# A change to a kernel

A Trainium2 kernel in raw Bass for eight cores. Each change is traced through the code before it is run; then its result is given, and at the end why.

## The inputs

From the reference program:

~~~python
kernel_name = 'mk_seq_postln_d1_jaxref_r8_698a29'
_drawn_inputs = setup_inputs
def setup_inputs(seed: int=0):
    np.random.seed(seed)
    _w = jnp.asarray
    def _L0_attn_setup():
        import jax, jax.numpy as jnp
        import numpy as np
        B, L = (4, 256)
        D_MODEL, D_INNER, D_STATE, DT_RANK, D_CONV = (128, 256, 16, 64, 4)
        key = jax.random.key(seed)
        ks = jax.random.split(key, 10)
        s = lambda k, shape, sc: jax.random.normal(k, shape, dtype=jnp.float32) * sc
        return {'x': s(ks[0], (B, L, D_MODEL), 1.0), 'W_in': s(ks[1], (2 * D_INNER, D_MODEL), D_MODEL ** (-0.5)), 'conv_w': s(ks[2], (D_INNER, D_CONV), D_CONV ** (-0.5)), 'conv_b': s(ks[3], (D_INNER,), 0.02), 'A_log': jnp.log(jnp.arange(1, D_STATE + 1, dtype=jnp.float32)), 'D': jnp.ones((D_INNER,), dtype=jnp.float32), 'W_x': s(ks[4], (DT_RANK + 2 * D_STATE, D_INNER), D_INNER ** (-0.5)), 'W_dt': s(ks[5], (D_INNER, DT_RANK), DT_RANK ** (-0.5)), 'b_dt': s(ks[6], (D_INNER,), 0.02) - 4.0, 'W_out': s(ks[7], (D_MODEL, D_INNER), D_INNER ** (-0.5))}
    _L0_attn_in = _L0_attn_setup()
    def _L0_ffn_setup():
        import jax, jax.numpy as jnp
        import numpy as np
        E = 8
        K = 2
        D = 128
        P = 512
        key = jax.random.key(seed)
        ks = jax.random.split(key, 8)
        s = lambda fan_in: 1.0 / np.sqrt(fan_in)
        x = jax.random.normal(ks[0], (2, 256, D), dtype=jnp.float32)
        W1 = jax.random.normal(ks[1], (E, D, P), dtype=jnp.float32) * s(D)
        b1 = jax.random.normal(ks[2], (E, P), dtype=jnp.float32) * 0.01
        W2 = jax.random.normal(ks[3], (E, P, D), dtype=jnp.float32) * s(P)
        b2 = jax.random.normal(ks[4], (E, D), dtype=jnp.float32) * 0.01
        Wr = jax.random.normal(ks[5], (D, E), dtype=jnp.float32) * s(D)
        br = jax.random.normal(ks[6], (E,), dtype=jnp.float32) * 0.01
        return {'x': x, 'W1': W1, 'b1': b1, 'W2': W2, 'b2': b2, 'Wr': Wr, 'br': br}
    _L0_ffn_in = _L0_ffn_setup()
    _d = {'L0_attn_x': _L0_attn_in['x'], 'L0_attn_W_in': _L0_attn_in['W_in'], 'L0_attn_conv_w': _L0_attn_in['conv_w'], 'L0_attn_conv_b': _L0_attn_in['conv_b'], 'L0_attn_A_log': _L0_attn_in['A_log'], 'L0_attn_D': _L0_attn_in['D'], 'L0_attn_W_x': _L0_attn_in['W_x'], 'L0_attn_W_dt': _L0_attn_in['W_dt'], 'L0_attn_b_dt': _L0_attn_in['b_dt'], 'L0_attn_W_out': _L0_attn_in['W_out'], 'L0_ffn_W1': _L0_ffn_in['W1'], 'L0_ffn_b1': _L0_ffn_in['b1'], 'L0_ffn_W2': _L0_ffn_in['W2'], 'L0_ffn_b2': _L0_ffn_in['b2'], 'L0_ffn_Wr': _L0_ffn_in['Wr'], 'L0_ffn_br': _L0_ffn_in['br']}
    _x0 = _d['L0_attn_x']
    _d['L0_attn_x'] = jax.random.normal(jax.random.fold_in(jax.random.key(seed), 1), (4, 1024, 128), dtype=_x0.dtype)
    del _x0
    return _d
def setup_inputs(seed=0):
    import zlib
    import numpy as np
    out = dict(_drawn_inputs(seed))
    spreads = {'L0_attn_D': (1.0, 0.2)}
    factors = {'L0_attn_b_dt': 64.0,
     'L0_ffn_b1': 8.0,
     'L0_ffn_b2': 8.0,
     'L0_attn_W_x': 8.0,
     'L0_attn_W_dt': 8.0,
     'L0_attn_A_log': 8.0}
    for name, (base, spread) in spreads.items():
        noise = np.random.default_rng([zlib.crc32(name.encode()), seed]).standard_normal(out[name].shape)
        drawn = base * np.exp(spread * noise) if base else spread * noise
        out[name] = jnp.asarray(drawn.astype(out[name].dtype))
    for name, factor in factors.items():
        out[name] = (out[name] * factor).astype(out[name].dtype)
    return out
~~~

## The kernel

This version passes the check below. Parts that the changes do not touch are left out, as marked.

~~~python
from contextlib import ExitStack
import numpy as np
import concourse.bass as bass
from concourse import mybir
F32 = mybir.dt.float32
F32R = mybir.dt.float32r
U8 = mybir.dt.uint8
ALU = mybir.AluOpType
ACT = mybir.ActivationFunctionType
AX_X = mybir.AxisListType.X
CORES = 8
P = 128
EPS = 1e-5
# ... lines 14 to 27 stand in the diff
    TC = HALF // CHUNKS
    NT = TC // P
    TAPS = 4
    assert DM == P and DH == 2 and RK == 64 and NS == 16 and NE == 8 and NC == 4 and HALF == 512 and TILES == 4
    widths = [("conv_w", DH * TAPS), ("conv_b", DH), ("d", DH), ("b1", NE * NC), ("b2", NE), ("wr", NE), ("br", NE),
              ("alog", NS), ("flag", 1)]
    at, col = {}, 0
    for name, width in widths:
        at[name] = slice(col, col + width)
        col += width
    NV = col
    NP = NS // 2
    PAIRS = CHUNKS * NP
    EF_RING, ABAR_RING, RING = 7, 6, 2
# ... lines 42 to 46 left out
    PAIR = 2 * DH * ROW
# ... lines 48 to 54 left out
    def sb(name, shape, dt=F32, scope=ctx):
        return scope.enter_context(nc.sbuf_tensor(name, shape, dt))
    def ps(name, shape):
        return ctx.enter_context(nc.psum_tensor(name, shape, F32))
    def sem(name):
        return ctx.enter_context(nc.semaphore(name))
    with ctx:
        mats = sb("mats", [P, 2 * DH + 2, P])
        wx, wout, ident, later_t = mats[:, 0:DH], mats[:, DH:2 * DH], mats[:, 2 * DH], mats[:, 2 * DH + 1]
        ones = sb("ones", [P, P])
        select = sb("select", [P, 2 * NS], F32R)
        w_in = sb("w_in", [P, 2 * DI])
        wdt = sb("wdt", [RK + 1, DI])
        vec = sb("vec", [P, NV])
        conv_w = vec[:, at["conv_w"]].rearrange("p (h k) -> p h k", h=DH)
        conv_b, d_skip, b1, b2, wr, br, alog, flag = (
            vec[:, at[n]] for n in ("conv_b", "d", "b1", "b2", "wr", "br", "alog", "flag"))
        a_exp, a_neg = sb("a_exp", [P, NS]), sb("a_neg", [P, NS])
        wr_hi, wr_lo = sb("wr_hi", [P, NE], F32R), sb("wr_lo", [P, NE], F32R)
        w1_hi, w1_lo = sb("w1_hi", [P, NE, PF], F32R), sb("w1_lo", [P, NE, PF], F32R)
        not_first = sb("not_first", [P, NT, NE])
# ... lines 76 to 81 stand in the diff
        b_warm = sb("b_warm", [P, TILES, NS, 2])
        u_w, u_m, dt_m = sb("u_w", [P, TILES, DI]), sb("u_m", [P, DH, HALF]), sb("dt_m", [P, DH, HALF])
        drive = [sb(f"drive{i}", [P, PAIR]) for i in range(RING)]
        h = [sb(f"h{i}", [P, PAIR]) for i in range(RING)]
        hc = [sb(f"hc{i}", [P, 2, DH, TC]) for i in range(RING)]
        carry = sb("carry", [P, NS, DH])
        acc = [sb(f"acc{c}", [P, 2, DH, TC]) for c in range(CHUNKS)]
        gated_y, skip = sb("gated_y", [P, DH, TC]), sb("skip", [P, DH, HALF])
        x1 = sb("x1", [P, TILES, DM])
# ... lines 91 to 103 left out
        w2 = sb("w2", [P, NE, NC, DM], scope=before_ctx)
# ... lines 105 to 108 left out
        w2_lo = sb("w2_lo", [P, NE, NC, DM], F32R)
# ... lines 110 to 112 left out
        ef = [e[:, 0:TILES * DI].rearrange("p (c d) -> p c d", c=TILES) for e in ef_room]
        w1_raw = hidden[:].rearrange("p a b -> p (a b)").rearrange("p (e f) -> p e f", e=NE)
        weight_flat = weight[:].rearrange("p e t -> p (e t)")
        xs_w = weight_flat[:, 0:DH * HALF].rearrange("p (h t) -> p h t", h=DH)
        dt_w = weight_flat[:, DH * HALF:2 * DH * HALF].rearrange("p (c d) -> p c d", c=TILES)
        abar_flat = abar[:].rearrange("p n r -> p (n r)")
# ... lines 119 to 126 stand in the diff
        b_copies = [weight_flat[:, i * 2 * TC:(i + 1) * 2 * TC] for i in range(len(POOL_DRIVES))]
        drive_rooms = [*drive, *ef_room[0:4]]
        DRIVE_ROOM = [n % RING for n in range(NP)] + [0, 1, 2, 3, 4, 5, 0, 1]
        drive_of = [drive_rooms[i][:] for i in DRIVE_ROOM]
        def unpadded(flat):
            return flat[:, 0:2 * DH * TC].rearrange("p (s h t) -> p s h t", s=2, h=DH)
# ... lines 133 to 137 left out
        dt_late = h[0][:, 0:DI]
        warmup = ef_room[0][:]
        LAST_IN_W2_ROOM = (10, 11, 12, 13)
        w2_hi = [w[:, 0:2 * PF].rearrange("p (e c d) -> p e c d", e=2, c=NC) for w in w2_hi_room[0:NE // 2]]
        hidden_hi = hidden_hi_room[:, 0:EXPERTS_HELD, 0:NC * TC].rearrange("p e (c t) -> p e c t", c=NC)
        hidden_of, hidden_lo = (ring[:].rearrange("p (e c) t -> p e c t", c=NC) for ring in (hidden, hidden_lo_ring))
        A, B, C = ps("A", [P, 1024]), ps("B", [P, 1024]), ps("C", [P, 1024])
# ... lines 145 to 151 stand in the diff
        b_rows, c_rows = (banks[0], banks[2]), (banks[1], banks[3])
        h0_bank = [banks[6 + i][:, DI:DI + 2 * DH].rearrange("p (h s) -> p s h", s=2) for i in range(2)]
        h0_rows_bank = [banks[6 + i][0:2, 0:DI] for i in range(2)]
        states_bank = banks[6]
        wide, y = banks[4:6], banks[6:8]
        y_of = [y[E % 2] for E in range(NE)] + [(banks[7], banks[1], banks[2], banks[6])[e % 4] for e in range(NE)]
        attn_bank = [(banks[7], banks[0])[c][:, 0:TC] for c in range(CHUNKS)]
        x1t_bank = [(banks[6], banks[1])[c][:, 0:TC] for c in range(CHUNKS)]
        score_bank = [(banks[7], banks[2])[c][:, 0:NT * NE] for c in range(CHUNKS)]
# ... lines 161 to 173 stand in the diff
        v_w_ready, v_m_ready, xst_ready = sem("v_w_ready"), sem("v_m_ready"), sem("xst_ready")
        abs_done, exp_done, ln_done, soft_step = (
            [sem(f"{n}_{side}") for side in ("w", "m")] for n in ("abs_done", "exp_done", "ln_done", "soft_step"))
        xst_copied, late_summed = sem("xst_copied"), sem("late_summed")
        dt_w_ready, dt_m_ready, u_w_ready, u_m_ready = sem("dt_w_ready"), sem("dt_m_ready"), sem("u_w_ready"), sem("u_m_ready")
        a_exp_ready, a_ready, later_ready = sem("a_exp_ready"), sem("a_ready"), sem("later_ready")
        e_ready, f_pool, f_dve, h0_ready = sem("e_ready"), sem("f_pool"), sem("f_dve"), sem("h0_ready")
        carry_ready, carried = sem("carry_ready"), sem("carried")
        abar_ready, b_ready, c_ready = sem("abar_ready"), sem("b_ready"), sem("c_ready")
        drive_dve, drive_pool, scan_done, hc_done = sem("drive_dve"), sem("drive_pool"), sem("scan_done"), sem("hc_done")
        heads_cleared, handed_on, hc_summed = sem("heads_cleared"), sem("handed_on"), sem("hc_summed")
        b_spread, b_copied = sem("b_spread"), sem("b_copied")
        acc_added = [sem(f"acc_added{c}") for c in range(CHUNKS)]
        h0_copied, b_warm_cleared = sem("h0_copied"), sem("b_warm_cleared")
        ef_read = sem("ef_read")
        dx_ready, skip_ready, sum_step, gated, attn_ready, res_done = (
            sem("dx_ready"), sem("skip_ready"), sem("sum_step"), sem("gated"), sem("attn_ready"), sem("res_done"))
        ln1_step, ln1_pow, ln1_done = sem("ln1_step"), sem("ln1_pow"), sem("ln1_done")
        ln2_step, ln2_pow, ln2_done = sem("ln2_step"), sem("ln2_pow"), sem("ln2_done")
        x1t_ready, x1t_hi_done, x1t_lo_done = sem("x1t_ready"), sem("x1t_hi_done"), sem("x1t_lo_done")
        score_ready, router_step, router_exp, route_turned, route_copied = (
            sem("score_ready"), sem("router_step"), sem("router_exp"), sem("route_turned"), sem("route_copied"))
        route_stored = sem("route_stored")
        weight_loaded = [sem(f"weight_loaded{i}") for i in range(4)]
        w1_hi_done, w1_split = sem("w1_hi_done"), sem("w1_split")
        w2_hi_done, w2_split = sem("w2_hi_done"), sem("w2_split")
        hidden_hi_act, hidden_hi_dve, hidden_lo_pool, hidden_lo_dve = (
            sem("hidden_hi_act"), sem("hidden_hi_dve"), sem("hidden_lo_pool"), sem("hidden_lo_dve"))
# ... lines 202 to 208 stand in the diff
        LO_ON_POOL = [(e, j) for e, j in HALVES if e < FFN_AHEAD and j == 0]
        LO_ON_DVE = [half for half in HALVES if half not in LO_ON_POOL]
        def half_of(ring, e, j):
            return ring[:, e % (EXPERTS_HELD), j * NC // 2:(j + 1) * NC // 2]
        def hidden_room_free(engine, e, j):
# ... lines 214 to 217 left out
        def hidden_rounded(engine, e, j):
            if (e, j) in HI_ON_ACT:
                engine.wait_ge(hidden_hi_act, HI_ON_ACT.index((e, j)) + 1)
            else:
                engine.wait_ge(hidden_hi_dve, HI_ON_DVE.index((e, j)) + 1)
# ... lines 223 to 243 left out
            return rows(pair)[:, :, :, 1:]
        def f_count(s):
            return 2 + sum(q not in F_ON_DVE for q in range(1, s + 1))
        def for_halves(bank):
            return bank.rearrange("p (s t) -> p s t", s=2).unsqueeze(2).to_broadcast([P, 2, DH, TC])
# ... lines 249 to 262 stand in the diff
                sp.wait_ge(route_stored, 16 * (c + 1))
                for k in range(4):
                    if c > 0:
                        sp.wait_ge(y_taken, NE * (c - 1) + 2 * k + 2)
                    else:
                        sp.wait_ge(drive_pool, len(POOL_DRIVES))
                    sp.dma_start(weight[:, 2 * k:2 * k + 2, :],
                                 route_dram[c, 2 * k:2 * k + 2].partition_broadcast(P)).then_inc(weight_loaded[k], 16)
                if c > 0:
                    sp.wait_ge(ln2_done, c)
                    sp.dma_start(out[(c - 1) * TC:c * TC].rearrange("(t p) c -> p t c", p=P),
                                 x1[:, tiles(c - 1), :]).then_inc(out_stored, 16)
            sp.wait_ge(ln2_done, CHUNKS)
            sp.dma_start(out[(CHUNKS - 1) * TC:].rearrange("(t p) c -> p t c", p=P),
                         x1[:, tiles(CHUNKS - 1), :]).then_inc(out_stored, 16)
            sp.wait_ge(out_stored, 16 * CHUNKS)
        @block.gpsimd
        def _(pool):
            pool.memset(not_first[:], 1.0).then_inc(pool_set, 1)
            pool.memset(minus_half[:], -0.5).then_inc(pool_set, 1)
            pool.memset(euler[:], float(np.e)).then_inc(pool_set, 1)
# ... lines 284 to 286 left out
            def rest_of_w1(k):
                two = slice(2 * k, 2 * k + 2)
                pool.wait_ge(w1_hi_done, k + 1)
                pool.tensor_tensor(w1_lo[:, two], w1_raw[:, two], w1_hi[:, two].bitcast(F32), ALU.subtract).then_inc(w1_split, 1)
# ... lines 291 to 301 left out
            for k, half in enumerate((late, early)):
                pool.wait_ge(xst_copied, 1)
                pool.wait_ge(dt_w_ready, k + 1)
                pool.tensor_tensor(u_w[:, half], dt_w[:, half], u_w[:, half], ALU.mult).then_inc(u_w_ready, 1)
            pool.wait_ge(u_w_ready, 2)
            for k, half in enumerate((late, early)):
                pool.wait_ge(e_ready, k + 1)
                pool.tensor_tensor(ef[0][:, half], ef[0][:, half], u_w[:, half], ALU.mult).then_inc(f_pool, 1)
            for s in range(1, NS):
                if s not in F_ON_DVE:
                    pool.wait_ge(e_ready, s + 2)
                    pool.tensor_tensor(ef[s % EF_RING][:], ef[s % EF_RING][:], u_w[:], ALU.mult).then_inc(f_pool, 1)
# ... lines 314 to 320 left out
            def gated_skip(c):
                pool.wait_ge(gate_ready, c + 1)
                pool.wait_ge(dx_ready, DH)
                pool.tensor_tensor(skip[:, :, tokens(c)], skip[:, :, tokens(c)], gate[:, :, tokens(c)],
                                   ALU.mult).then_inc(skip_ready, 1)
            def drive_in(n):
                i = POOL_DRIVES.index(n)
# ... lines 328 to 331 left out
                u = u_m[:, :, tokens(n // NP)].unsqueeze(1).to_broadcast([P, 2, DH, TC])
                pool.tensor_tensor(steps(drive_of[n]), u, for_halves(b_copies[i]), ALU.mult).then_inc(drive_pool, 1)
            def power(step, value, done, v, r):
                pool.wait_ge(step, value)
                pool.tensor_tensor(r[:], v[:], minus_half[:], ALU.pow).then_inc(done, 1)
# ... lines 337 to 344 left out
            def rest_of_w2(k):
                pool.wait_ge(w2_hi_done, k + 1)
                pool.wait_ge(y_ready, 2 * k + 2)
                pool.tensor_tensor(w2_lo[:, 2 * k:2 * k + 2], w2[:, 2 * k:2 * k + 2], w2_hi[k].bitcast(F32),
# ... lines 349 to 385 left out
            add_expert(1, 2)
            power(ln2_step, LN, ln2_pow, vareps2, rstd2)
            for e in range(3, NE - 2):
                add_expert(1, e)
            power(ln2_step, 2 * LN, ln2_pow, vareps2, rstd2)
# ... lines 391 to 415 stand in the diff
            def soft_exp(side, e, k):
                w = columns(1 - k)
                act.wait_ge(abs_done[side], k + 1)
                act.activation(e[:, w], e[:, w], ACT.Exp, scale=(1.0, -1.0)[side]).then_inc(exp_done[side], 1)
            def soft_ln(side, e, log, k):
                w = columns(1 - k)
                act.wait_ge(exp_done[side], k + 1)
# ... lines 423 to 442 stand in the diff
            act.wait_ge(xdbl_m_ready, 1)
            act.copy(dt_rank_m[0:RK, :], xdbl_bank[0:RK, :]).then_inc(main_copied, 1)
            soft_ln(0, e_w, l_w, 0)
            soft_ln(0, e_w, l_w, 1)
            act.copy(bc_parts[RK:P, :], xdbl_bank[RK:P, :]).then_inc(main_copied, 1)
            act.copy(bc_low, xdbl_bank[RK + 2 * NS:P, :]).then_inc(main_copied, 1)
# ... lines 449 to 451 left out
            for j in range(2):
                ins = act.copy(b_warm[:, :, j::2, j], bw_bank[:, :, j::2])
            ins.then_inc(warm_copied, 1)
            for k in range(2):
                act.wait_ge(v_m_ready, k + 1)
                act.activation(e_m[:, columns(1 - k)], vm_bank[1 - k], ACT.Abs).then_inc(abs_done[1], 1)
            for k in range(2):
# ... lines 459 to 464 stand in the diff
                act.activation(ef[s % EF_RING][:], later_bank, ACT.Exp, scale=a_neg[:, s:s + 1]).then_inc(e_ready, 1)
            def decay(c, s):
                n = c * NP + s // 2
                if n == 0:
                    act.wait_ge(dt_m_ready, 2)
# ... lines 470 to 475 left out
            def copy_h0_rows(k):
# ... lines 477 to 479 left out
                act.copy(h0_rows[k % 2], h0_rows_bank[k % 2]).then_inc(h0_copied, 1)
            def carry_out(k):
                act.wait_ge(scan_done, k + 1)
                act.copy(carry[:, 2 * k:2 * k + 2, :], rows(h[k % RING][:])[:, :, :, TC]).then_inc(carried, 1)
            act.wait_ge(a_ready, 1)
            for k, half in enumerate((slice(TILES // 2, TILES), slice(0, TILES // 2))):
                act.wait_ge(later_ready, k + 1)
                act.activation(ef[0][:, half], later_bank[:, half], ACT.Exp, scale=a_neg[:, 0:1]).then_inc(e_ready, 1)
# ... lines 488 to 490 left out
            for s in range(NS - AHEAD):
# ... lines 492 to 497 left out
                if s == 7:
                    round_w1(3)
            def hand_on(n):
# ... lines 501 to 503 left out
                act.copy(heads(drive_of[n]), carry[:, 2 * k:2 * k + 2, :]).then_inc(handed_on, 1)
            def copy_b(i):
                act.wait_ge(b_spread, i + 1)
                act.wait_ge(acc_added[0], max(n for n in range(NP) if HC_ROOM[n] in (2, 3)))
                act.copy(b_copies[i], wide[i % 2]).then_inc(b_copied, 1)
# ... lines 509 to 515 left out
            act.preload_act_table(ACT.Silu)
# ... lines 517 to 520 left out
            for c in range(CHUNKS):
                act.wait_ge(z_ready, c + 1)
                act.activation(gate[:, :, tokens(c)], z_bank[c].rearrange("p (h t) -> p h t", h=DH),
                               ACT.Silu).then_inc(gate_ready, 1)
# ... lines 525 to 536 left out
            def x1_hi(c):
# ... lines 538 to 540 left out
                act.copy(x1t_hi[:], x1t_bank[c]).then_inc(x1t_hi_done, 1)
            def rows_of_route(c):
# ... lines 543 to 545 left out
                act.copy(route_rows[:], route_bank[c]).then_inc(route_copied, 1)
            def round_w2(k):
                if k == 0:
                    act.wait_ge(w2_loaded, 16)
                act.wait_ge(scan_done, LAST_IN_W2_ROOM[k] + 1)
                act.copy(w2_hi[k], w2[:, 2 * k:2 * k + 2]).then_inc(w2_hi_done, 1)
            def gelus(c):
                for pair in range(NE * NC // 2):
# ... lines 554 to 563 left out
                    for j in range(2):
                        ins = act.activation(hidden[:, (2 * G + j) % HIDDEN, :], wide[G % 2][:, j * TC:(j + 1) * TC],
                                             ACT.Gelu_apprx_tanh, bias=b1[:, 2 * pair + j:2 * pair + j + 1])
                    ins.then_inc(gelu_done, 1)
                    e, j = divmod(pair, 2)
                    if c > 0 and j == 1 and (e, 0) in HI_ON_ACT:
                        act.wait_ge(gelu_done, G)
                        hidden_room_free(act, e, 0)
                        act.copy(half_of(hidden_hi, e, 0), half_of(hidden_of, e, 0)).then_inc(hidden_hi_act, 1)
# ... lines 573 to 577 left out
            gelus(0)
            x1_hi(1)
            gelus(1)
        @block.vector
        def _(dve):
            dve.memset(warmup, 0.0).then_inc(warmup_set, 1)
# ... lines 584 to 612 stand in the diff
            dve.tensor_tensor(select[:], ident[:, RK:RK + 2 * NS], ident[:, RK + 2 * NS:P], ALU.add).then_inc(select_set, 1)
            for k in range(2):
                w = columns(1 - k)
                dve.wait_ge(v_w_ready, k + 1)
                dve.tensor_scalar(e_w[:, w], A[:, w], EXP_CAP, None, ALU.min).then_inc(abs_done[0], 1)
            def softplus(side, bank, e, log, poly, small, dt, done):
                def begin(k):
                    w = columns(1 - k)
                    dve.wait_ge(exp_done[side], k + 1)
                    dve.tensor_scalar(poly[:, w], e[:, w], -0.5, 1.0, ALU.mult, ALU.add).then_inc(soft_step[side], 1)
                    dve.tensor_scalar(small[:, w], e[:, w], LOG1P_SMALL, None, ALU.is_lt).then_inc(soft_step[side], 1)
                def square(k, stepped):
                    w = columns(1 - k)
                    dve.wait_ge(soft_step[side], stepped)
                    dve.tensor_tensor(poly[:, w], poly[:, w], e[:, w], ALU.mult).then_inc(soft_step[side], 1)
                def mend(k, stepped):
                    w = columns(1 - k)
                    dve.wait_ge(soft_step[side], stepped)
                    dve.wait_ge(ln_done[side], k + 1)
                    dve.copy_predicated(log[:, w], small[:, w], poly[:, w]).then_inc(soft_step[side], 1)
                def add(k, stepped):
                    w = columns(1 - k)
                    dve.wait_ge(soft_step[side], stepped)
                    if side == 0:
                        dve.tensor_tensor(dt[:, w], bank[:, w], log[:, w], ALU.max).then_inc(done, 1)
                    else:
                        dve.scalar_tensor_tensor(out=dt[:, w], in0=bank[:, w], scalar=0.0, in1=log[:, w], op0=ALU.max,
                                                 op1=ALU.add).then_inc(done, 1)
# ... lines 641 to 651 left out
            dve.tensor_scalar(a_neg[:], a_exp[:], -1.0, None, ALU.mult).then_inc(a_ready, 1)
# ... lines 653 to 655 left out
            dve.wait_ge(xs_ready, 2 * DH)
            dve.tensor_tensor(u_m[:], dt_m[:], xs_m[:], ALU.mult).then_inc(u_m_ready, 1)
            def carry_in(k):
# ... lines 659 to 661 left out
                dve.tensor_scalar(heads(drive_of[k]), h0_bank[k % 2], flag[:, 0:1], None, ALU.mult).then_inc(carry_ready, 1)
            def drive_in(n):
                if n == 0:
                    dve.wait_ge(u_m_ready, 1)
                i = DVE_DRIVES.index(n)
                dve.wait_ge(b_ready, i + 1)
                drive_room_free(dve, n)
                u = u_m[:, :, tokens(n // NP)].unsqueeze(1).to_broadcast([P, 2, DH, TC])
                dve.tensor_tensor(steps(drive_of[n]), u, for_halves(b_rows[i % 2]), ALU.mult).then_inc(drive_dve, 1)
            def scan(n):
                c, k = divmod(n, NP)
                if n in POOL_DRIVES:
                    dve.wait_ge(drive_pool, POOL_DRIVES.index(n) + 1)
                else:
                    dve.wait_ge(drive_dve, DVE_DRIVES.index(n) + 1)
# ... lines 677 to 688 left out
                dve.tensor_tensor_scan(h[n % RING][:], abar_of[n], drive_of[n], 0.0, ALU.mult, ALU.add).then_inc(scan_done, 1)
            def times_c(n):
# ... lines 691 to 698 left out
                elif before in PE_ADDS:
                    dve.wait_ge(hc_summed, PE_ADDS.index(before) + 1)
                else:
                    dve.wait_ge(acc_added[before // NP], max(before % NP, 1))
                dve.tensor_tensor(hc_of[n], steps(h[n % RING][:]), for_halves(c_rows[n % 2]), ALU.mult).then_inc(hc_done, 1)
# ... lines 704 to 714 left out
            def gate_y_first():
# ... lines 716 to 721 left out
                dve.tensor_tensor(gated_y[:], gated_y[:], gate[:, :, tokens(0)], ALU.mult).then_inc(gated, 1)
            def gate_y_end():
# ... lines 724 to 729 left out
                dve.tensor_tensor(gated_y[:], gated_y[:], gate[:, :, tokens(1)], ALU.mult).then_inc(gated, 1)
            def statistics(c, st, mv, ve, step):
                first = (2 * NT + 1) * c
                for i in range(NT):
                    dve.bn_stats(st[:, i, :], x1[:, c * NT + i, :]).then_inc(step, 1)
# ... lines 735 to 739 left out
            def normalise(c, powered, mv, r, done):
                dve.wait_ge(powered, c + 1)
                for i in range(NT):
                    ins = dve.tensor_scalar(x1[:, c * NT + i, :], x1[:, c * NT + i, :], mv[:, i, 0:1], r[:, i:i + 1],
                                            ALU.subtract, ALU.mult)
                ins.then_inc(done, 1)
            def residual(c):
                dve.wait_ge(attn_ready, c + 1)
                if c == 0:
                    dve.wait_ge(x_tok_loaded, 16)
                dve.tensor_tensor(x1[:, tiles(c), :], attn_bank[c].rearrange("p (t d) -> p t d", t=NT), x1[:, tiles(c), :],
# ... lines 751 to 755 left out
            def over_experts(column):
                return column.unsqueeze(2).to_broadcast([P, NT, NE])
            def router(c):
# ... lines 759 to 761 left out
                dve.tensor_tensor(score[:], score_bank[c].rearrange("p (t e) -> p t e", t=NT),
                                  br.unsqueeze(1).to_broadcast([P, NT, NE]), ALU.add).then_inc(router_step, 1)
# ... lines 764 to 776 left out
                dve.tensor_tensor_scan(rank[:].rearrange("p t e -> p (t e)"), not_first[:].rearrange("p t e -> p (t e)"),
                                       equal[:].rearrange("p t e -> p (t e)"), 0.0, ALU.mult,
# ... lines 779 to 781 left out
                dve.tensor_scalar(room[:], n_above[:], -1.0, 2.0, ALU.mult, ALU.add).then_inc(router_step, 1)
# ... lines 783 to 785 left out
                dve.tensor_tensor(rank[:], rank[:], equal[:], ALU.mult).then_inc(router_step, 1)
# ... lines 787 to 791 left out
                dve.tensor_tensor(emask[:], escore[:], chosen[:], ALU.mult).then_inc(router_step, 1)
# ... lines 793 to 799 left out
                dve.tensor_tensor(route[:], emask[:], over_experts(einv[:]), ALU.mult).then_inc(router_step, 1)
            def weigh(c, e):
# ... lines 802 to 808 left out
                dve.scalar_tensor_tensor(out=(weighted[e % 2] if e else total[c % 2])[:], in0=y_of[E][:, 0:TC],
                                         scalar=b2[:, e:e + 1], in1=weight[:, e, :], op0=ALU.add, op1=ALU.mult).then_inc(y_taken, 1)
# ... lines 811 to 821 left out
            def add_experts(c):
                dve.wait_ge(sum_ready, c + 1)
                dve.tensor_tensor(x1[:, tiles(c), :], sum_bank[c].rearrange("p (t d) -> p t d", t=NT), x1[:, tiles(c), :],
# ... lines 825 to 835 left out
            def decayed(s):
                dve.wait_ge(u_w_ready, 2)
                dve.wait_ge(e_ready, s + 2)
                dve.tensor_tensor(ef[s % EF_RING][:], ef[s % EF_RING][:], u_w[:], ALU.mult).then_inc(f_dve, 1)
# ... lines 840 to 910 left out
                if e == 2:
                    norm2_end(0)
            add_experts(1)
            statistics2(1)
            norm2_end(1)
# ... lines 916 to 938 stand in the diff
                ins = pe.matmul(xdbl_bank[0:RK, :], wx[:, i, 0:RK], xs_w[:, i, :], start=(i == 0), stop=(i == DH - 1))
            ins.then_inc(xdbl_w_ready, 1)
            for t in range(TILES):
                for i in range(DH):
                    ins = pe.transpose(xst_bank[:, t, i * P:(i + 1) * P], xs_w[:, i, t * P:(t + 1) * P], ident)
            ins.then_inc(xst_ready, 1)
            pe.wait_ge(warm_copied, 1)
            pe.wait_ge(dve_set, 1)
            pe.wait_ge(wdt_loaded, 16)
            for t in reversed(range(TILES)):
                ins = pe.matmul(vw_bank[:, t, :], dt_rank_w[:, t * P:(t + 1) * P], wdt[:], start=True, stop=True)
                if t % 2 == 0:
                    ins.then_inc(v_w_ready, 1)
            for i in range(DH):
# ... lines 953 to 959 stand in the diff
                                    stop=(i == DH - 1))
            ins.then_inc(b_warm_ready, 1)
            pe.wait_ge(main_copied, 1)
            for i in reversed(range(DH)):
                pe.matmul(vm_bank[i], wdt[:, i * P:(i + 1) * P], dt_rank_m[:], start=True, stop=True).then_inc(v_m_ready, 1)
# ... lines 965 to 970 left out
            pe.matmul(later_bank[:, 0:2, :], ones[:], dt_late.unsqueeze(1).to_broadcast([P, 2, DI]), start=True, stop=False)
# ... lines 972 to 976 left out
            for _ in range(3):
                pe.matmul(banks[7], ident, x_sb[:, 0:512], start=True, stop=True)
            def spread(bank, first, n, ready):
                c, k = divmod(n, NP)
                for j in range(2):
                    row = first + 2 * k + j
                    ins = pe.matmul(bank[:, j * TC:(j + 1) * TC], select[RK:P, row:row + 1].to_broadcast([RK, P]),
                                    bc_parts[RK:P, tokens(c)], start=True, stop=True)
                ins.then_inc(ready, 1)
            def rows_of_b(n):
# ... lines 987 to 992 left out
                if n in DVE_DRIVES:
                    i = DVE_DRIVES.index(n)
# ... lines 995 to 1007 left out
            def start_state(s, of_tiles=tuple(reversed(range(TILES)))):
                k = s // 2
                for t in of_tiles:
# ... lines 1011 to 1018 left out
                    elif s in F_ON_DVE:
                        pe.wait_ge(f_dve, F_ON_DVE.index(s) + 1)
# ... lines 1021 to 1044 left out
            def x1_turn(c):
                pe.wait_ge(ln1_done, c + 1)
                for t in range(NT):
                    ins = pe.transpose(x1t_bank[c][:, t * P:(t + 1) * P], x1[:, c * NT + t, :], ident)
# ... lines 1049 to 1079 left out
            def second_layer(c, e):
                E = NE * c + e
                if E == 0:
                    pe.wait_ge(w2_loaded, 16)
# ... lines 1084 to 1093 left out
                if c > 0:
                    pe.wait_ge(w2_split, e // 2 + 1)
                    for k in range(NC):
                        if k % 2 == 0:
                            half = e, k // 2
                            if half in LO_ON_POOL:
                                pe.wait_ge(hidden_lo_pool, LO_ON_POOL.index(half) + 1)
                            else:
                                pe.wait_ge(hidden_lo_dve, LO_ON_DVE.index(half) + 1)
# ... lines 1103 to 1106 left out
                for k in range(NC):
                    if k % 2 == 0:
                        pe.wait_ge(gelu_done, (NC * E + k) // 2 + 1)
                    ins = pe.matmul(y_of[E][:, 0:TC], w2[:, e, k, :], hidden[:, (NC * E + k) % HIDDEN, :], start=(k == 0),
# ... lines 1111 to 1127 left out
                for t in range(NT):
                    w = slice(t * P, (t + 1) * P)
                    ins = pe.matmul(sum_bank[c][:, w], weighted[(NE - 1) % 2][:, w], ident, start=False, stop=(t == NT - 1))
                ins.then_inc(sum_ready, 1)
            def keep_warm(bank, count):
                for _ in range(count):
# ... lines 1134 to 1139 stand in the diff
                                    start=True, stop=True)
                ins.then_inc(z_ready, 1)
            LATE_STATES = 2
            rows_of_b(0)
            rows_of_c(0)
            for k in range(NP):
# ... lines 1146 to 1182 left out
            def experts(c):
# ... lines 1184 to 1201 left out
            keep_warm(banks[6], 3)
            rows_then("turn", 0)
            x1_turn(0)
            keep_warm(banks[7], 1)
            experts(0)
# ... lines 1207 to 1209 left out
            experts(1)
            sum_turn(1)
def layout(inputs):
    x = np.asarray(inputs["L0_attn_x"])
    batches, length, width = x.shape
    half = length // 2
    per_batch = CORES // batches
    w_x = np.asarray(inputs["L0_attn_W_x"])
    w_dt = np.asarray(inputs["L0_attn_W_dt"])
    inner, rank = w_dt.shape
    halves = lambda v: np.asarray(v).reshape(inner // P, P).T
    every = lambda v: np.broadcast_to(np.asarray(v), (P, len(v)))
    conv_w = np.asarray(inputs["L0_attn_conv_w"])
    b1 = np.asarray(inputs["L0_ffn_b1"])
    vec = np.concatenate([
        conv_w.reshape(inner // P, P, -1).transpose(1, 0, 2).reshape(P, -1),
        halves(inputs["L0_attn_conv_b"]), halves(inputs["L0_attn_D"]),
        b1.reshape(-1, P).T, np.asarray(inputs["L0_ffn_b2"]).T, np.asarray(inputs["L0_ffn_Wr"]),
        every(inputs["L0_ffn_br"]), every(inputs["L0_attn_A_log"])], axis=1)
    as_tiles = lambda w: w.reshape(inner // P, P, P).transpose(1, 0, 2)
# ... lines 1230 to 1239 stand in the diff
    for core in range(CORES):
# ... lines 1241 to 1248 stand in the diff
    from concourse import bacc
# ... lines 1250 to 1258 stand in the diff
~~~

## The check

Each version is built for the chip and then run in the instruction-level simulator with its race detector on. The run must end, and the outputs must be finite and agree with the reference within bounds. A version can fail by a data race, a semaphore race, a deadlock, NaN or inf, wrong values, a read of memory that it has not written, or a refusal by the build. The simulator fills memory that was never written with NaN and refuses most reads of bytes that still belong to an earlier tile. The race detector takes semaphore waits and drains, with what follows from them, as order. Queue order serves between TensorE's matmuls and transposes, except in the row-tile case below; on another engine it does not order a compute instruction's write after an earlier compute instruction's read, whatever the distance. It also counts as data races, when nothing orders them, two engines on one PSUM bank and 32-partition quadrant, reads included; two matmuls from different row tiles of one tiling mode into one bank and quadrant; and two Pool instructions in which different Q7 cores both read or both write the same 16 partitions, the cores being counted from each operand's start partition. A wait on an engine's compute instruction covers its earlier compute instructions. Most reads of SBUF or PSUM bytes last written under another tensor's name are refused, padding included.

## Change 1, to the kernel above

~~~diff
--- before.py
+++ after.py
@@ -14,14 +14,14 @@
 LOG1P_SMALL = 2.0 ** -8
 EXP_CAP = 40.0
 EXP_LN = "natural_log_exp_and_others"
-def mamba_moe_half(nc, xt, x_tok_in, w_in_in, taps_in, mats_in, wdt_in, vec_in, w1_in, w2_in, out):
-    DM, TOKENS = xt.shape
-    HALF = TOKENS // 2
+def mamba_moe_half(nc, xt, x_tok_in, w_in_in, mats_in, wdt_in, vec_in, w1_in, w2_in, out):
+    DM, HALF = xt.shape[1:]
+    TOKENS = 2 * HALF
     DI = wdt_in.shape[1]
     DH = DI // P
     RK = wdt_in.shape[0] - 1
     NS = (P - RK) // 4
-    NE, _, PF = w1_in.shape
+    NE, PF = 2 * w1_in.shape[0], w1_in.shape[3]
     NC = PF // P
     TILES = HALF // P
     CHUNKS = 2
@@ -76,6 +76,7 @@
         minus_half = sb("minus_half", [P, NT])
         euler = sb("euler", [P, NT])
         x_sb = sb("x_sb", [P, TOKENS])
+        xr_tail = sb("xr_tail", [P, DH, TAPS - 1])
         xs_m = sb("xs_m", [P, DH, HALF])
         gate = sb("gate", [P, DH, HALF])
         bc_parts = sb("bc_parts", [P, HALF], F32R)
@@ -119,8 +120,6 @@
         WIDE = DH * HALF
         e_w, l_w, p_w, e_m, l_m, p_m = (abar_flat[:, i * WIDE:(i + 1) * WIDE] for i in range(6))
         small_w, small_m = (h[1][:, i * WIDE // 4:(i + 1) * WIDE // 4].bitcast(U8) for i in range(2))
-        tap_rows, w_taps = (drive[i][:, 0:TAPS * P].rearrange("p (k c) -> p k c", k=TAPS)
-                            for i in range(2))
         dt_rank_w, dt_rank_m = (hc[1][0:RK + 1, i].rearrange("p h t -> p (h t)") for i in range(2))
         bc_low = hc[0][RK + 2 * NS:P].rearrange("p s h t -> p (s h t)")[:, 0:HALF]
         h0_rows = [w[0:2, 0:DI] for w in weighted]
@@ -145,7 +144,6 @@
         bank6, bank7 = ps("bank6", [P, 512]), ps("bank7", [P, 512])
         banks = [A[:, 0:512], A[:, 512:1024], B[:, 0:512], B[:, 512:1024], C[:, 0:512], C[:, 512:1024], bank6[:], bank7[:]]
         xr_bank, z_bank, xdbl_bank = banks[0:4], banks[4:6], banks[6]
-        tail_bank = banks[7][:, 0:TAPS - 1]
         bw_bank = banks[7][:, 0:TILES * NS].rearrange("p (c s) -> p c s", c=TILES)
         vw_bank, vm_bank = A[:].rearrange("p (c d) -> p c d", c=TILES), banks[2:4]
         xst_bank = later_bank = C[:].rearrange("p (c d) -> p c d", c=TILES)
@@ -161,13 +159,13 @@
         route_bank = [(banks[7], banks[3])[c][0:NE, 0:TC] for c in range(CHUNKS)]
         sum_bank = [(banks[6], banks[0])[c][:, 0:TC] for c in range(CHUNKS)]
         route_dram = nc.dram_tensor("route_scratch", (CHUNKS, NE, TC), F32, kind="Internal").ap()
-        w_in_loaded, xw_loaded, xm_loaded, vec_loaded = sem("w_in_loaded"), sem("xw_loaded"), sem("xm_loaded"), sem("vec_loaded")
+        w_xr_loaded, w_z_loaded = sem("w_xr_loaded"), sem("w_z_loaded")
+        xw_loaded, xm_loaded, vec_loaded = sem("xw_loaded"), sem("xm_loaded"), sem("vec_loaded")
         mats_loaded, wdt_loaded, w1_loaded = sem("mats_loaded"), sem("wdt_loaded"), [sem(f"w1_loaded{i}") for i in range(4)]
         w2_loaded, x_tok_loaded = sem("w2_loaded"), sem("x_tok_loaded")
-        tap_rows_loaded, w_taps_ready = sem("tap_rows_loaded"), sem("w_taps_ready")
         warmup_set, dve_set, pool_set, wr_split, select_set = (
             sem("warmup_set"), sem("dve_set"), sem("pool_set"), sem("wr_split"), sem("select_set"))
-        xr_ready, conv_begun, conv_step = sem("xr_ready"), sem("conv_begun"), sem("conv_step")
+        xr_ready, conv_begun, conv_step, tail_copied = sem("xr_ready"), sem("conv_begun"), sem("conv_step"), sem("tail_copied")
         xs_ready, z_ready, gate_ready = sem("xs_ready"), sem("z_ready"), sem("gate_ready")
         xdbl_w_ready, b_warm_ready, warm_copied = sem("xdbl_w_ready"), sem("b_warm_ready"), sem("warm_copied")
         xdbl_m_ready, main_copied, bc_ready = sem("xdbl_m_ready"), sem("main_copied"), sem("bc_ready")
@@ -202,7 +200,6 @@
         w1_ready, gelu_done, y_ready, y_taken, ffn_added = (
             sem("w1_ready"), sem("gelu_done"), sem("y_ready"), sem("y_taken"), sem("ffn_added"))
         sum_ready, sum_taken, out_stored = sem("sum_ready"), sem("sum_taken"), sem("out_stored")
-        XR_ORDER, CONV_ON_DVE, CONV_ON_PE = (0, 2, 1, 3), (0, 2, 3), 1
         HALVES = [(e, j) for e in range(NE) for j in range(2)]
         HI_ON_ACT = [(e, j) for e, j in HALVES if e >= FFN_AHEAD and j == 0]
         HI_ON_DVE = [half for half in HALVES if half not in HI_ON_ACT]
@@ -249,14 +246,16 @@
         block = ctx.enter_context(nc.Block())
         @block.sync
         def _(sp):
-            sp.dma_start(w_in[:], w_in_in).then_inc(w_in_loaded, 16)
-            sp.dma_start(x_sb[:, 0:HALF], xt[:, 0:HALF]).then_inc(xw_loaded, 16)
-            sp.dma_start(x_sb[:, HALF:TOKENS], xt[:, HALF:TOKENS]).then_inc(xm_loaded, 16)
+            sp.dma_start(w_in[:, 0:DI], w_in_in[0]).then_inc(w_xr_loaded, 16)
+            sp.dma_start(x_sb[:, 0:HALF], xt[0]).then_inc(xw_loaded, 16)
+            sp.dma_start(x_sb[:, HALF:TOKENS], xt[1]).then_inc(xm_loaded, 16)
+            sp.dma_start(mats[:], mats_in).then_inc(mats_loaded, 16)
+            sp.dma_start(wdt[:], wdt_in).then_inc(wdt_loaded, 16)
             for k in range(4):
-                sp.dma_start(w1_raw[:, 2 * k:2 * k + 2], w1_in[2 * k:2 * k + 2].rearrange("e d f -> d e f")).then_inc(
-                    w1_loaded[k], 16)
-            sp.dma_start(w2[:], w2_in.rearrange("e (c p) d -> p e c d", p=P)).then_inc(w2_loaded, 16)
-            sp.dma_start(x1[:], x_tok_in.rearrange("(t p) c -> p t c", p=P)).then_inc(x_tok_loaded, 16)
+                sp.dma_start(w1_raw[:, 2 * k:2 * k + 2], w1_in[k]).then_inc(w1_loaded[k], 16)
+            sp.dma_start(w_in[:, DI:2 * DI], w_in_in[1]).then_inc(w_z_loaded, 16)
+            sp.dma_start(w2[:], w2_in).then_inc(w2_loaded, 16)
+            sp.dma_start(x1[:], x_tok_in).then_inc(x_tok_loaded, 16)
             for c in range(CHUNKS):
                 sp.wait_ge(route_copied, c + 1)
                 sp.dma_start(route_dram[c], route_rows[:]).then_inc(route_stored, 16)
@@ -391,25 +390,17 @@
         @block.scalar
         def _(act):
             act.dma_start(vec[:], vec_in).then_inc(vec_loaded, 16)
-            act.dma_start(tap_rows, taps_in.partition_broadcast(P)).then_inc(tap_rows_loaded, 16)
-            act.dma_start(mats[:], mats_in).then_inc(mats_loaded, 16)
-            act.dma_start(wdt[:], wdt_in).then_inc(wdt_loaded, 16)
             act.preload_act_table(ACT.Silu)
             def conv_begin(k):
                 dst = xs_w if k < DH else xs_m[:]
                 i = k % DH
-                act.wait_ge(xr_ready, XR_ORDER.index(k) + 1)
+                act.wait_ge(xr_ready, k + 1)
                 act.activation(dst[:, i, :], xr_bank[k], ACT.Identity, bias=conv_b[:, i:i + 1],
                                scale=conv_w[:, i, TAPS - 1:TAPS]).then_inc(conv_begun, 1)
             def silu_x(k):
                 dst = xs_w if k < DH else xs_m[:]
-                if k in CONV_ON_DVE:
-                    act.wait_ge(conv_step, (TAPS - 1) * (CONV_ON_DVE.index(k) + 1))
-                    act.activation(dst[:, k % DH, :], dst[:, k % DH, :], ACT.Silu).then_inc(xs_ready, 1)
-                else:
-                    act.wait_ge(xr_ready, XR_ORDER.index(k) + 1)
-                    act.activation(dst[:, k % DH, :], xr_bank[k], ACT.Silu,
-                                   bias=conv_b[:, k % DH:k % DH + 1]).then_inc(xs_ready, 1)
+                act.wait_ge(conv_step, (TAPS - 1) * (k + 1))
+                act.activation(dst[:, k % DH, :], dst[:, k % DH, :], ACT.Silu).then_inc(xs_ready, 1)
             def round_w1(k):
                 act.wait_ge(w1_loaded[k], 16)
                 act.copy(w1_hi[:, 2 * k:2 * k + 2], w1_raw[:, 2 * k:2 * k + 2]).then_inc(w1_hi_done, 1)
@@ -423,20 +414,20 @@
                 act.activation(log[:, w], e[:, w], ACT.Ln, bias=1.0).then_inc(ln_done[side], 1)
             act.wait_ge(vec_loaded, 16)
             conv_begin(0)
+            conv_begin(1)
             conv_begin(2)
+            silu_x(0)
+            conv_begin(3)
             act.copy(wr_hi[:], wr).then_inc(wr_split, 1)
+            silu_x(1)
             round_w1(0)
-            silu_x(0)
-            round_w1(1)
-            silu_x(1)
-            conv_begin(3)
             silu_x(2)
-            round_w1(2)
             act.wait_ge(xdbl_w_ready, 1)
             act.copy(dt_rank_w[0:RK, :], xdbl_bank[0:RK, :]).then_inc(warm_copied, 1)
             act.wait_ge(xst_ready, 1)
             act.copy(u_w[:], xst_bank).then_inc(xst_copied, 1)
             silu_x(3)
+            round_w1(1)
             act.preload_act_table_set(EXP_LN)
             soft_exp(0, e_w, 0)
             soft_exp(0, e_w, 1)
@@ -459,6 +450,7 @@
                 soft_exp(1, e_m, k)
             for k in range(2):
                 soft_ln(1, e_m, l_m, k)
+            round_w1(2)
             def decay_to_end(s):
                 if s >= EF_RING:
                     act.wait_ge(ef_read, s - EF_RING + 1)
@@ -584,29 +576,28 @@
             dve.memset(ones[:], 1.0)
             dve.memset(dt_rank_w[RK:RK + 1, :], 1.0)
             dve.memset(dt_rank_m[RK:RK + 1, :], 1.0).then_inc(dve_set, 1)
-            dve.wait_ge(w_in_loaded, 16)
-            dve.wait_ge(tap_rows_loaded, 16)
-            w_of_unit = w_in[:, CONV_ON_PE * P:(CONV_ON_PE + 1) * P].unsqueeze(1).to_broadcast([P, TAPS, P])
-            dve.tensor_tensor(w_taps, w_of_unit, tap_rows, ALU.mult).then_inc(w_taps_ready, 1)
             def conv_taps(k):
                 dst = xs_w if k < DH else xs_m[:]
                 i = k % DH
-                done = (TAPS - 1) * CONV_ON_DVE.index(k)
-                dve.wait_ge(conv_begun, CONV_ON_DVE.index(k) + 1)
+                done = (TAPS - 1) * k
+                dve.wait_ge(conv_begun, k + 1)
+                if k >= DH:
+                    dve.wait_ge(tail_copied, DH)
                 for back in range(1, TAPS):
                     tap = conv_w[:, i, TAPS - 1 - back:TAPS - back]
                     if back > 1:
                         dve.wait_ge(conv_step, done)
                     if k >= DH:
-                        end = tail_bank if k - DH == CONV_ON_PE else xr_bank[k - DH][:, HALF - (TAPS - 1):HALF]
-                        dve.scalar_tensor_tensor(out=dst[:, i, 0:back], in0=end[:, TAPS - 1 - back:], scalar=tap,
+                        dve.scalar_tensor_tensor(out=dst[:, i, 0:back], in0=xr_tail[:, i, TAPS - 1 - back:], scalar=tap,
                                                  in1=dst[:, i, 0:back], op0=ALU.mult, op1=ALU.add)
                     ins = dve.scalar_tensor_tensor(out=dst[:, i, back:HALF], in0=xr_bank[k][:, 0:HALF - back], scalar=tap,
                                                    in1=dst[:, i, back:HALF], op0=ALU.mult, op1=ALU.add)
                     ins.then_inc(conv_step, 1)
                     done += 1
-            for k in CONV_ON_DVE:
+            for k in range(2 * DH):
                 conv_taps(k)
+                if k < DH:
+                    dve.tensor_copy(xr_tail[:, k, :], xr_bank[k][:, HALF - (TAPS - 1):HALF]).then_inc(tail_copied, 1)
             dve.wait_ge(wr_split, 1)
             dve.tensor_tensor(wr_lo[:], wr, wr_hi[:].bitcast(F32), ALU.subtract).then_inc(wr_split, 1)
             dve.wait_ge(mats_loaded, 16)
@@ -916,23 +907,16 @@
         @block.tensor
         def _(pe):
             pe.wait_ge(warmup_set, 1)
-            pe.matmul(banks[7], warmup[:, 0:P], warmup[:, 0:512], start=True, stop=True)
-            pe.wait_ge(w_in_loaded, 16)
+            for _ in range(2):
+                pe.matmul(banks[7], warmup[:, 0:P], warmup[:, 0:512], start=True, stop=True)
+            pe.wait_ge(w_xr_loaded, 16)
             pe.wait_ge(xw_loaded, 16)
-            for k in XR_ORDER:
+            for k in range(2 * DH):
                 i, side = k % DH, k // DH
-                if side:
+                if k == DH:
                     pe.wait_ge(xm_loaded, 16)
-                if k != CONV_ON_PE:
-                    ins = pe.matmul(xr_bank[k], w_in[:, i * P:(i + 1) * P], x_sb[:, side * HALF:(side + 1) * HALF], start=True,
-                                    stop=True)
-                else:
-                    pe.wait_ge(w_taps_ready, 1)
-                    for back in range(TAPS):
-                        ins = pe.matmul(xr_bank[k][:, back:HALF], w_taps[:, TAPS - 1 - back, :], x_sb[:, 0:HALF - back],
-                                        start=(back == 0), stop=(back == TAPS - 1))
-                    ins = pe.matmul(tail_bank, w_in[:, k * P:(k + 1) * P], x_sb[:, HALF - (TAPS - 1):HALF], start=True, stop=True)
-                ins.then_inc(xr_ready, 1)
+                pe.matmul(xr_bank[k], w_in[:, i * P:(i + 1) * P], x_sb[:, side * HALF:(side + 1) * HALF], start=True,
+                          stop=True).then_inc(xr_ready, 1)
             pe.wait_ge(mats_loaded, 16)
             for i in range(DH):
                 pe.wait_ge(xs_ready, i + 1)
@@ -953,7 +937,7 @@
                 pe.wait_ge(xs_ready, DH + i + 1)
                 ins = pe.matmul(xdbl_bank, wx[:, i, :], xs_m[:, i, :], start=(i == 0), stop=(i == DH - 1))
             ins.then_inc(xdbl_m_ready, 1)
-            pe.wait_ge(conv_step, (TAPS - 1) * len(CONV_ON_DVE))
+            pe.wait_ge(conv_step, (TAPS - 1) * 2 * DH)
             for t in range(TILES):
                 for i in range(DH):
                     ins = pe.matmul(bw_bank[:, t, :], xs_w[:, i, t * P:(t + 1) * P], wx[:, i, RK:RK + NS], start=(i == 0),
@@ -1134,6 +1118,7 @@
                     pe.matmul(bank, ident, w_in[:, 0:512], start=True, stop=True)
             def gate_z(c):
                 pe.wait_ge(e_ready, NS + 1)
+                pe.wait_ge(w_z_loaded, 16)
                 main = slice(HALF + c * TC, HALF + (c + 1) * TC)
                 for i in range(DH):
                     ins = pe.matmul(z_bank[c][:, i * TC:(i + 1) * TC], w_in[:, DI + i * P:DI + (i + 1) * P], x_sb[:, main],
@@ -1230,10 +1215,15 @@
     mats = np.concatenate([
         as_tiles(np.concatenate([w_x, w_x[rank:]], axis=0).T), as_tiles(np.asarray(inputs["L0_attn_W_out"]).T),
         np.eye(P, dtype=np.float32)[:, None], np.tri(P, k=-1, dtype=np.float32)[:, None]], axis=1)
+    in_parts = lambda w, n: w.reshape(w.shape[0], n, -1).transpose(1, 0, 2)
+    w1 = np.asarray(inputs["L0_ffn_W1"])
+    w2 = np.asarray(inputs["L0_ffn_W2"])
+    experts = len(w1)
     shared = {
-        "w_in": np.asarray(inputs["L0_attn_W_in"]).T,
+        "w_in": in_parts(np.asarray(inputs["L0_attn_W_in"]).T, 2),
         "w_dt": np.concatenate([w_dt.T, np.asarray(inputs["L0_attn_b_dt"])[None]], axis=0),
-        "taps": conv_w[P:2 * P].T, "mats": mats, "w1": np.asarray(inputs["L0_ffn_W1"]), "w2": np.asarray(inputs["L0_ffn_W2"]),
+        "mats": mats, "w1": w1.reshape(experts // 2, 2, *w1.shape[1:]).transpose(0, 2, 1, 3),
+        "w2": w2.reshape(experts, -1, P, width).transpose(2, 0, 1, 3),
     }
     shared = {f"in_{name}": np.ascontiguousarray(a) for name, a in shared.items()}
     cores = []
@@ -1241,8 +1231,8 @@
         b, second = divmod(core, per_batch)
         main = x[b, second * half:(second + 1) * half]
         warm = x[b, 0:half] if second else np.zeros((half, width), x.dtype)
-        cores.append({**shared, "in_x_t": np.ascontiguousarray(np.concatenate([warm, main], axis=0).T),
-                      "in_x_tok": np.ascontiguousarray(main),
+        cores.append({**shared, "in_x_t": np.ascontiguousarray(np.stack([warm.T, main.T])),
+                      "in_x_tok": np.ascontiguousarray(main.reshape(half // P, P, width).transpose(1, 0, 2)),
                       "in_vec": np.concatenate([vec, np.full((P, 1), float(second), np.float32)], axis=1)})
     return cores, (batches, length, width)
 def kernel(**inputs):
@@ -1250,9 +1240,9 @@
     from concourse.bass_utils import run_bass_kernel_spmd
     cores, shape = layout(inputs)
     nc = bacc.Bacc("TRN2", target_bir_lowering=False, num_devices=1)
-    names = ["x_t", "x_tok", "w_in", "taps", "mats", "w_dt", "vec", "w1", "w2"]
+    names = ["x_t", "x_tok", "w_in", "mats", "w_dt", "vec", "w1", "w2"]
     args = [nc.dram_tensor(f"in_{n}", cores[0][f"in_{n}"].shape, F32, kind="ExternalInput").ap() for n in names]
-    out = nc.dram_tensor("out", cores[0]["in_x_tok"].shape, F32, kind="ExternalOutput").ap()
+    out = nc.dram_tensor("out", (shape[0] * shape[1] // CORES, shape[2]), F32, kind="ExternalOutput").ap()
     mamba_moe_half(nc, *args, out)
     r = run_bass_kernel_spmd(nc, cores, core_ids=list(range(CORES)))
     return np.concatenate([r.results[c]["out"] for c in range(CORES)], axis=0).reshape(shape)
~~~

### Trace

1. Inventory, in diff order.
- Signature drops `taps_in`; DM, HALF, NE and PF come from new DRAM shapes.
- New SBUF tensor `xr_tail` [128, 2, 3].
- `tap_rows`/`w_taps` (views of `drive`) and `tail_bank` (bank 7) go.
- Semaphores: `w_in_loaded` splits into `w_xr_loaded`/`w_z_loaded`; `tap_rows_loaded` and `w_taps_ready` go; `tail_copied` is added; XR_ORDER and the CONV_ON names go.
- SP now issues mats and wdt, and loads w_in in halves, w1/w2/x_tok in new layouts.
- ACT: conv order 0..3, `silu_x` with one form, `round_w1` calls moved.
- DVE: four `conv_taps` and two tail copies.
- PE: two warm-up matmuls, plain xr loop, `conv_step` wait of 12, `gate_z` waits for `w_z_loaded`.
- Host: layouts, names, out shape.

2. Shapes. `in_parts(W_in.T, 2)` takes (128, 512) to (128, 2, 256) to (2, 128, 256); part 0 is columns 0:256, the xr half, and lands in `w_in[:, 0:DI]`. xt is (2, 128, 512), so `DM, HALF = xt.shape[1:]` gives 128, 512 and TOKENS 1024. w1 becomes (4, 128, 2, 512): NE = 8, PF = `shape[3]` = 512, and `w1_in[k]` is (128, 2, 512), expert 2k+j at j, which matches `w1_raw[:, 2k:2k+2]`. w2 goes (8, 4, 128, 128) to (p, e, c, d), matching `w2` [P, NE, NC, DM]. x_tok goes (4, 128, 128) to (p, t, c), matching the old "(t p) c -> p t c". out is 4·1024/8 = 512 by 128. The names list and signature agree in order: x_t, x_tok, w_in, mats, w_dt, vec, w1, w2. Values land where they did before.

3. xr on PE. For k = 0..3, `xr_bank[k]` is bank k, with `w_in[:, i*P:(i+1)*P]` in columns 0:256, covered by `pe.wait_ge(w_xr_loaded, 16)`; x_sb is covered by `xw_loaded`, and at k == 2 by `xm_loaded`. `xr_ready` climbs 1..4 in k order, so ACT's `xr_ready, k + 1` fits.

4. Liveness of the conv chain. ACT: begin 0, 1, 2; silu 0 needs `conv_step` 3; begin 3; silu 1 needs 6; `round_w1(0)`; silu 2 needs 9; then `xdbl_w_ready`. DVE: taps 0 needs `conv_begun` 1, tail copy 0, taps 1 needs 2, tail copy 1, taps 2 needs 3 and `tail_copied` 2, taps 3 needs 4. Begin 3 depends only on silu 0 and PE's fourth matmul. PE's xdbl needs `xs_ready` 1 and 2, which precede ACT's wait for `xdbl_w_ready`. No cycle here.

5. Step waits inside `conv_taps`. k = 0: done 0; back 1 runs after `conv_begun`; back 2 waits for 1, back 3 for 2; the end value is 3. k = 2: done starts at 6; back 2 waits for 7, back 3 for 8; end 9. k = 3 ends at 12. In each back of the main side, the head writes 0:back and the body writes back:512, which are disjoint; the increment sits on the later body and covers the head. The body reads `xr_bank[k][:, 0:HALF - back]`, the right shift. One input is PSUM, the other SBUF.

6. Tail values. `xr_tail[:, k]` holds warm columns 509..511. For dst[0:back], `xr_tail[:, i, 3-back:]` gives back columns starting at HALF - back, which is what token t - back needs. All three columns are written before the read, and DVE itself waits for `tail_copied, DH`, so the same-engine read is fenced as the Trainium skill's Vector page requires (its drain does not make read-after-write safe).

7. Question: can PE overwrite bank 1 while DVE still copies the tail out? `vw_bank` is A, banks 0 and 1. silu 1 waits only for `conv_step` 6, which precedes tail copy 1, so `xs_ready` 2 does not cover that copy. PE's vw matmuls, however, wait for `warm_copied, 1`. ACT issues that copy after `silu_x(2)`, which waits for `conv_step` 9; those steps lie behind DVE's wait for `tail_copied` 2. Hence both tail copies and taps 0 and 1 finish before vw. ACT's own reads of banks 0 and 1 precede that copy too. The chain holds through silu 2.

8. Banks 2 and 3. `vm_bank` is written after PE's `conv_step, (TAPS - 1) * 2 * DH` = 12, so DVE has finished there and ACT's begins precede it. Taps 3 reads bank 3 and `xr_tail`, no longer a bank that vw overwrites. During conv, ACT reads bank k+1 while DVE reads bank k; on any one bank, begin precedes taps by `conv_begun`. Bank 7 holds only PE warm-up output before `bw_bank`, so losing `tail_bank` leaves no DVE reader. Bank 6 is rewritten for main after PE waited for `warm_copied`.

9. Counters. `xs_ready` still totals 4: PE waits i+1, then DH+i+1 = 3 and 4, matching silu order; DVE's `xs_ready, 2 * DH` is met. `conv_begun` gets four ACT increments in order; `conv_step` and `tail_copied` come from DVE alone. No wait can be met by two different increments.

10. Removed waits. DVE lost `w_in_loaded` and `tap_rows_loaded`; it no longer reads w_in, and `vec` reaches it through ACT's `vec_loaded` then `conv_begun`. PE lost `w_taps_ready`; `ones` and the dt_rank rows have their own `dve_set` wait. mats readers keep `mats_loaded`; wdt keeps `wdt_loaded`. The drives lose an early user only.

11. `round_w1` moves. Order is still 0, 1, 2, 3, so `w1_hi_done` k+1 keeps its meaning. Could Pool block on `w1_hi_done` 3 while ACT needs Pool? Before `round_w1(2)`, printed ACT waits are on PE, DVE or ACT (`xst_ready`, `abs_done`, `exp_done`, `v_m_ready`); DVE's softplus waits are on ACT and itself. Pool would merely start u_w later. Where Pool calls `rest_of_w1` is partly left out.

12. Split w_in: who reads columns 256:512? `gate_z` now waits for `w_z_loaded`. `keep_warm` also reads `w_in[:, 0:512]`, with no wait of its own. Its printed calls stand after the state and row loop, just before `x1_turn(0)`, whose x1 needs the gated attention. That follows gate values, hence `gate_z`, though the printed call order of `gate_z` is left out. The early warm matmul reads `x_sb[:, 0:512]` instead, covered by `xw_loaded`. No printed `keep_warm` call is shown ahead of `gate_z`.

13. Space and legality: `xr_tail` adds 24 bytes per partition; the total cannot be formed. Tail copies read PSUM fp32 on VectorE, which is legal. DMAs keep 128 partitions with contiguous rows.

14. Weighing: the riskiest new access is tail copy 1 from bank 1 against the vw matmuls; `dve.wait_ge(tail_copied, DH)` with silu 2 and `warm_copied` closes it. The residual risk is `keep_warm` reading the z half, and it rests on unseen call order. The version is expected to pass.

Verdict before the run: it passes the check (chance of passing: 87 in 100).

### Result

The version passed the check. It also gave the right result on a Trainium2 chip.

## Why change 1 passed

A near version failed with a data race:

~~~text
PsumBankConflict: PSUM bank conflict (core 0): Activation READ(A) and the earlier DVE READ(A) both use PSUM bank 0, partitions 0-31, and nothing orders them: the earlier instruction is DVE instruction #5 and engine Activation is only synchronized with DVE instructions through #1.
[cut]
~~~

From that version to this one:

~~~diff
--- before.py
+++ after.py
@@ -398,6 +398,4 @@
                 act.activation(dst[:, i, :], xr_bank[k], ACT.Identity, bias=conv_b[:, i:i + 1],
                                scale=conv_w[:, i, TAPS - 1:TAPS]).then_inc(conv_begun, 1)
-            def copy_tail(k):
-                act.copy(xr_tail[:, k, :], xr_bank[k][:, HALF - (TAPS - 1):HALF]).then_inc(tail_copied, 1)
             def silu_x(k):
                 dst = xs_w if k < DH else xs_m[:]
@@ -418,6 +416,4 @@
             conv_begin(0)
             conv_begin(1)
-            copy_tail(0)
-            copy_tail(1)
             conv_begin(2)
             silu_x(0)
@@ -601,4 +597,6 @@
             for k in range(2 * DH):
                 conv_taps(k)
+                if k < DH:
+                    dve.tensor_copy(xr_tail[:, k, :], xr_bank[k][:, HALF - (TAPS - 1):HALF]).then_inc(tail_copied, 1)
             dve.wait_ge(wr_split, 1)
             dve.tensor_tensor(wr_lo[:], wr, wr_hi[:].bitcast(F32), ALU.subtract).then_inc(wr_split, 1)
~~~

The easiest place to break is the saving of the last three `xr` columns. Two engines read each `xr_bank`: ACT in `conv_begin(k)` and DVE in `conv_taps(k)`. The check and the Trainium skill's PSUM page both count two engines reading one bank and quadrant as a conflict.

Here every pair is ordered. ACT's read ends in `conv_begun`, and DVE starts only after `dve.wait_ge(conv_begun, k + 1)`. The tail is then copied by `dve.tensor_copy(xr_tail[:, k, :], ...)`, on the engine that already owns the bank. Before the tail is used, `dve.wait_ge(tail_copied, DH)` fences the read.

The near version put this copy on ACT, in `copy_tail(0)` and `copy_tail(1)` right after `conv_begin(1)`. `conv_begun` had already let DVE into bank 0, and no ACT wait for DVE's taps stood before `copy_tail(0)`. The message reports an Activation read and an earlier DVE read on bank 0 with nothing ordering them; these are `copy_tail(0)` and a read in `conv_taps(0)`, since ACT's other early read of bank 0, in `conv_begin(0)`, precedes DVE's reads by `conv_begun`.

PE's later overwrite of banks 0 and 1 is held by `pe.wait_ge(warm_copied, 1)`. That copy follows `silu_x(2)`, whose `conv_step` 9 comes after both tail copies.

The trace in hindsight. The forecast was right. Step 8 decided it ("begin precedes taps by `conv_begun`"), with steps 6 and 7 for the tail; the trace ranked the PE overwrite as riskier than the ACT/DVE pair that broke the near version.

False words:
- Step 8, taps 3 reads "no longer a bank that vw overwrites": before the change taps 3 took its end from `tail_bank` in bank 7, and it was taps 2 that read a vw bank, `xr_bank[0]`.
- Step 8, "ACT reads bank k+1 while DVE reads bank k": ACT can be two banks ahead, since `conv_begin(2)` waits only for `xr_ready`; the order on each bank is not affected.
- Step 11, "printed ACT waits are on PE, DVE or ACT": `vec_loaded` and `w1_loaded` are DMA waits.
- Step 12, "just before `x1_turn(0)`": `keep_warm(banks[7], 1)` stands after it. That x1 depends on the gate does not order the first call, which precedes `x1_turn(0)`.
- Step 13, "DMAs keep 128 partitions": `wdt` has RK + 1 = 65.

Steps 11 and 12 rested partly on left-out lines; the pass settles both doubts for the simulator.

To carry over. When a small PSUM read is moved between engines, check that the engine now reading that bank is ordered with every other engine reading it, since two reads also conflict, and that the saved copy is waited for before its use.
